# A change to a kernel

A Trainium2 kernel in raw Bass. Each change is traced through the code before it is run; then its result is given, and at the end why.

## The inputs

From the reference program:

~~~python
kernel_name = 'mk_flamingo_gated_d2_seqx_r8_f9cc7d'
~~~

The reference program's inputs, by name, type and shape:

~~~text
x: float32 [16, 64, 128]
ctx_1024: float32 [16, 64, 128]
fside_1xSxS2_0: float32 [1, 64, 64]
mask_BxS2_bk0: bool [16, 64]
g_xattn: float32 [2]
g_ffn: float32 [2]
L0_xattn_Wq: float32 [128, 128]
L0_xattn_bq: float32 [128]
L0_xattn_Wk: float32 [128, 128]
L0_xattn_bk: float32 [128]
L0_xattn_Wv: float32 [128, 128]
L0_xattn_bv: float32 [128]
L0_xattn_Wo: float32 [128, 128]
L0_xattn_bo: float32 [128]
L0_ffn_gate_w: float32 [8, 128]
L0_ffn_shared_gate: float32 [256, 128]
L0_ffn_shared_up: float32 [256, 128]
L0_ffn_shared_down: float32 [128, 256]
L0_ffn_r_gate: float32 [8, 256, 128]
L0_ffn_r_up: float32 [8, 256, 128]
L0_ffn_r_down: float32 [8, 128, 256]
L1_xattn_in_proj_w: float32 [384, 128]
L1_xattn_in_proj_b: float32 [384]
L1_xattn_out_proj_w: float32 [128, 128]
L1_xattn_out_proj_b: float32 [128]
L1_ffn_wi_w: float32 [512, 128]
L1_ffn_wo_w: float32 [128, 512]
L1_ffn_lora_As: float32 [8, 16, 128]
L1_ffn_lora_Bs: float32 [8, 512, 16]
L1_ffn_top_k_indices: int32 [2]
L1_ffn_top_k_values: float32 [2]
~~~

## The kernel

This version passes the check below. Parts that the changes do not touch are left out, as marked.

~~~python
from contextlib import ExitStack
import concourse.bass as bass
from concourse import mybir
F32 = mybir.dt.float32
BF16 = mybir.dt.bfloat16
U32 = mybir.dt.uint32
I32 = mybir.dt.int32
ALU = mybir.AluOpType
ACT = mybir.ActivationFunctionType
AX = mybir.AxisListType
B, S, D = 16, 64, 128
H, DK = 16, 8
T = B * S
P = 128
TILES = T // P
CH = 2
TPC = TILES // CH
TC = T // CH
PIECES = 4
TPP = TILES // PIECES
PAIRS = B // 2
UNITS = PAIRS * 2
HH = H // 2
# ... lines 24 to 29 stand in the diff
RANK, TOPK = 16, 2
SCALE = DK ** -0.5
EPS = 1e-5
NEG = -3.4028234663852886e38
WK, WV, BK, BV, BQ = 0, D, 2 * D, 2 * D + 1, 2 * D + 2
WQ, WO, WGATE = 2 * D + 3, 3 * D + 3, 4 * D + 3
# ... lines 36 to 42 stand in the diff
    return bass.AP(ap.tensor, ap.offset, [list(d) for d in ap.ap] + [[0, n]])
def mid_bcast(ap, n):
# ... lines 45 to 58 stand in the diff
        cst = sb("cst", [P, CONST_COLS])
        cstb = sb("cstb", [P, 2 * P], BF16)
        row = sb("row", [P, ROW_COLS])
        wsh = sb("wsh", [P, 3 * F])
        wgu = sb("wgu", [P, E * 2 * F])
        wdn = sb("wdn", [P, E * 2 * D])
        wf1 = sb("wf1", [P, 2 * F1])
# ... lines 66 to 71 stand in the diff
        xres = [xr[0], xr[1], xr[0], xr[1], xr[0]]
        xb = sb("xb", [P, TILES, D])
        xn = sb("xn", [P, TILES, D])
        xnT = sb("xnT", [P, T])
# ... lines 76 to 79 left out
        rstd = sb("rstd", [P, TILES])
        nmr = sb("nmr", [P, TILES])
        KT = sb("KT", [P, T])
# ... lines 83 to 89 stand in the diff
        Pe = sb("Pe", [P, 3, HH * S])
        mx = sb("mx", [P, 4, HH])
# ... lines 92 to 95 left out
        hsT = big[:, 0:2 * T].rearrange("p (f t) -> p f t", f=2)
        XS = big[:, 2 * T:2 * T + SLOT_TILES * ROW].rearrange("p (j c) -> p j c", c=ROW)
# ... lines 98 to 104 left out
        eq = sb("eq", [P, TILES, E])
        wv = sb("wv", [P, TILES, E])
        lmax = sb("lmax", [P, TILES])
        fmx = sb("fmx", [P, TILES])
        oh = sb("oh", [P, TILES, E], BF16)
        th = sb("th", [P, TILES])
        score = sb("score", [P, TILES])
        cmp8 = sb("cmp8", [P, E, 8])
        nt = sb("nt", [P, E])
        nt8 = sb("nt8", [P, E, 8])
        base = sb("base", [P, E])
        endt = sb("endt", [P, E])
        sl = sb("sl", [P, TILES, E])
        slo = sb("slo", [P, TILES, E])
        slotf = sb("slotf", [P, TILES])
        slot = sb("slot", [P, TILES], U32)
# ... lines 121 to 126 stand in the diff
        o = o + SLOT_TILES * D + T
        hr = big[:, o:o + 2 * F].rearrange("p (a f) -> p a f", a=2)
        hrT = big[:, o + 2 * F:o + 4 * F].rearrange("p (a f) -> p a f", a=2)
        ident = cst[:, ID:ID + P]
        onesx = cst[:, ONESX:ONESX + 64].rearrange("p (a c) -> p a c", a=2)
        tri, ones_bf = cstb[:, 0:P], cstb[:, P:2 * P]
# ... lines 133 to 140 stand in the diff
        s_kp, s_kt, s_vp, s_ve, s_qp, s_qt = map(sem, ("s_kp", "s_kt", "s_vp", "s_ve", "s_qp", "s_qt"))
        s_ve_, s_pow, s_nmr, s_xnv, s_xna, s_xT, s_xnT = map(
            sem, ("s_var", "s_pow", "s_nmr", "s_xnv", "s_xna", "s_xT", "s_xnT"))
        s_S, s_add, s_mx, s_sub, s_exp, s_T, s_pt, s_av, s_oT, s_op, s_res = map(
            sem, ("s_S", "s_add", "s_mx", "s_sub", "s_exp", "s_T", "s_pt", "s_av", "s_oT", "s_op", "s_res"))
        s_bm = sem("s_bm")
        s_lg, s_lmax, s_th, s_oh, s_pre, s_slot, s_te, s_xs = map(
            sem, ("s_lg", "s_lmax", "s_th", "s_oh", "s_pre", "s_slot", "s_te", "s_xs"))
        s_shp, s_sht, s_shh, s_sdn, s_shr = map(sem, ("s_shp", "s_sht", "s_shh", "s_sdn", "s_shr"))
        s_t1, s_xsT, s_gu, s_rt, s_rh, s_t2, s_hT, s_y, s_ys = map(
# ... lines 151 to 161 stand in the diff
            return slice(c * TPC, (c + 1) * TPC)
        def cols(c, n=TC):
            return slice(c * n, (c + 1) * n)
# ... lines 165 to 168 left out
        def bank3(i, n):
            return bank[i][:, 0:n * (512 // n)].rearrange("p (a b) -> p a b", a=n)
        @block.sync
        def _(sp):
            for c in range(CH):
                sp.dma_start(xr[0][:, tiles(c), :], x_in.rearrange("(i p) d -> p i d", p=P)[:, tiles(c), :])\
                    .then_inc(d_x, 16)
# ... lines 176 to 185 stand in the diff
                m = mask[r:r + 1, :]
                sp.dma_start(msk[S * r:S * r + S, :, :],
                             bass.AP(m.tensor, m.offset, [[0, S], [2 * S, PAIRS], [1, S]])).then_inc(d_bm, 16)
            sp.dma_start(wf1[:, :], ffn1).then_inc(d_f1, 16)
            sp.wait_ge(s_T, UNITS)
            sp.dma_start(xs[:, :, D:ROW].bitcast(U32), tok_ids.rearrange("p (i c) -> p i c", c=4)).then_inc(d_tok, 16)
            sp.wait_ge(d_top, 16)
            sp.wait_ge(s_S, UNITS)
            for k in range(TOPK):
                i = sp.value_load(tki[0:1, k:k + 1], min_val=0, max_val=E - 1)
# ... lines 196 to 210 stand in the diff
                    .then_inc(d_yg, 16)
            for c in range(CH):
                sp.wait_ge(s_fin, c + 1)
                sp.dma_start(out.rearrange("(i p) d -> p i d", p=P)[:, tiles(c), :], xres[4][:, tiles(c), :])\
                    .then_inc(d_out, 16)
            sp.wait_ge(d_out, 16 * CH)
        @block.gpsimd
        def _(pool):
            links = [0]
            def link(ins):
                links[0] += 1
                ins.then_inc(g_chain, 1)
                pool.wait_ge(g_chain, links[0])
# ... lines 224 to 230 left out
            def residual_base(layer, c):
# ... lines 232 to 236 left out
                pool.tensor_tensor(xb[:, tiles(c), :], xres[2 * layer][:, tiles(c), :],
                                   mid_bcast(bo[:, :], TPC), ALU.add).then_inc(s_xb, 1)
            for c in range(CH):
# ... lines 240 to 246 stand in the diff
            for c in range(CH):
                residual_base(0, c)
            for a in range(PIECES):
# ... lines 250 to 260 stand in the diff
                                        out_offset=bass.IndirectOffsetOnAxis(ap=XS.bitcast(U32)[:, j, D:D + 1], axis=0),
                                        in_=ys[:, j, :], in_offset=None,
                                        bounds_check=T - 1, oob_is_err=False).then_inc(d_yscat, 16)
# ... lines 264 to 278 left out
        def _(act):
            act.dma_start(cst[:, :], consts).then_inc(d_cst, 16)
            act.dma_start(wat[0][:, :], att0).then_inc(d_att0, 16)
            act.dma_start(cstb[:, :].bitcast(mybir.dt.uint16), constb).then_inc(d_cst, 16)
            act.wait_ge(d_row, 16)
            act.activation(tg[:, :], row[:, GATES:GATES + 4], ACT.Tanh).then_inc(s_tg, 1)
            def k_evac(layer):
# ... lines 286 to 294 stand in the diff
                for i in range(a * TPP + (q + 1) % 2, (a + 1) * TPP):
                    ins = act.activation(xn[:, i, :], xres[q][:, i, :], ACT.Identity,
                                         bias=nmr[:, i:i + 1], scale=rstd[:, i:i + 1])
                ins.then_inc(s_xna, 1)
            def xnT_evac(q, a):
                act.wait_ge(s_xT, PIECES * q + a + 1)
                act.activation(xnT[:, cols(a, TPP * P)], bank[XT_BANK[q][a]][:, 0:TPP * P], ACT.Copy).then_inc(s_xnT, 1)
            def shared_tanh(n):
                act.wait_ge(s_shp, n + 1)
# ... lines 304 to 309 stand in the diff
                    act.wait_ge(s_h1, s - 1)
                act.activation(r1[:, s % 2, :], bank[2 * (s % 3) + 1][:, :], ACT.Relu).then_inc(s_r1, 1)
            def attention(layer):
                for u in range(UNITS + 1):
# ... lines 314 to 319 left out
                    if u >= 1:
                        w = u - 1
                        act.wait_ge(s_T, U)
                        act.activation(PT[:, 4 * (w % 2):4 * (w % 2) + 4, cols(w // 2, P)],
                                       bank3(2 + w % 2, 4), ACT.Copy).then_inc(s_pt, 1)
                    q = 2 * layer + 1
                    if u == 11:
                        normalise(q, 0)
                    if u == 14:
# ... lines 329 to 363 stand in the diff
                    act.wait_ge(s_t1, j + 1)
                    if j >= 2:
                        act.wait_ge(s_gu, j - 1)
                    act.activation(xsT[:, j % 2, :], bank[j % 2][:, 0:P], ACT.Copy).then_inc(s_xsT, 1)
# ... lines 368 to 389 left out
        def _(dve):
            links = [0]
            def link(ins):
                links[0] += 1
                ins.then_inc(v_chain, 1)
                dve.wait_ge(v_chain, links[0])
# ... lines 396 to 410 left out
            def normalise(q, c):
                mean_rstd(q, 2 * c, 2)
                for a in (2 * c, 2 * c + 1):
                    i = a * TPP
                    dve.tensor_scalar(xn[:, i, :], xres[q][:, i, :], mv[:, i, 0:1], rstd[:, i:i + 1],
                                      ALU.subtract, ALU.mult).then_inc(s_xnv, 1)
            def bias_cols(layer):
                dve.tensor_scalar(bvb[:, :], ident, 0.0, wat[layer][:, BV:BV + 1], ALU.mult, ALU.add).then_inc(s_bvb, 1)
            def bias_out(layer):
                dve.wait_ge(s_ob, layer + 1)
                link(dve.tensor_tensor(bo[:, :], bank[OB_BANK[layer]][:, 0:D], row[:, (BO0, BO1)[layer]:(BO0, BO1)[layer] + D],
                                       ALU.add))
                dve.tensor_scalar(bo[:, :], bo[:, :], tg[:, layer:layer + 1], None, ALU.mult).then_inc(s_bo, 1)
            def v_evac(layer):
                for c in range(CH):
                    dve.wait_ge(s_vp, CH * layer + c + 1)
                    src = bank[V_BANK[layer][c]][:, :].rearrange("p (b a e d) -> p b a e d", b=HH, a=4, e=2)
                    for r in range(2):
                        for e in range(2):
                            o = (2 * e + r) * DK
                            ins = dve.tensor_copy(
                                Vx[S * r:S * r + S, c * HH:(c + 1) * HH, e::2, o:o + DK], src[S * r:S * r + S, :, :, e, :])
                    ins.then_inc(s_ve, 1)
# ... lines 434 to 460 left out
            def residual(layer, a):
                dve.wait_ge(s_op, PAIRS * layer + TPP * (a + 1))
                dve.wait_ge(s_xb, CH * layer + a // 2 + 1)
                dve.scalar_tensor_tensor(out=xres[2 * layer + 1][:, piece(a), :],
                                         in0=bank[6][:, 0:TPP * D].rearrange("p (i d) -> p i d", i=TPP),
                                         scalar=tg[:, layer:layer + 1], in1=xb[:, piece(a), :],
# ... lines 467 to 472 stand in the diff
                    unit(layer, 2 * bp)
                    if bp in (5, 7):
# ... lines 475 to 480 left out
                norm(layer, 6)
                residual(layer, 2)
# ... lines 483 to 491 stand in the diff
                dve.wait_ge(s_sht, n + 1)
                link(dve.scalar_tensor_tensor(out=gac[:, n % 2, :], in0=tnh[:, n % 2, :], scalar=1.0,
                                              in1=bank[g][:, :], op0=ALU.add, op1=ALU.mult))
                dve.scalar_tensor_tensor(out=hsT[:, f, cols(c)], in0=gac[:, n % 2, :], scalar=0.5,
                                         in1=bank[up][:, :], op0=ALU.mult, op1=ALU.mult).then_inc(s_shh, 1)
            def ffn1_step(s):
# ... lines 498 to 502 left out
                dve.scalar_tensor_tensor(out=h1T[:, f, cols(c)], in0=r1[:, s % 2, :], scalar=row[:, TOPV + 1:TOPV + 2],
                                         in1=r0[:, s % 2, :], op0=ALU.mult, op1=ALU.add).then_inc(s_h1, 1)
            for c in range(CH):
                dve.wait_ge(d_x, 32)
                stats(0, 2 * c, 2)
            dve.wait_ge(d_cst, 32)
# ... lines 509 to 521 stand in the diff
            dve.wait_ge(s_tg, 1)
# ... lines 523 to 567 stand in the diff
            for j in range(SLOT_TILES + 2):
                if j < SLOT_TILES:
# ... lines 570 to 575 left out
                    dve.scalar_tensor_tensor(out=hr[:, j % 2, :], in0=gac[:, j % 2, 0:F], scalar=0.5,
                                             in1=g[:, F:2 * F], op0=ALU.mult, op1=ALU.mult).then_inc(s_rh, 1)
                if j >= 2:
# ... lines 579 to 584 stand in the diff
                    dve.wait_ge(d_f1, 16)
                dve.tensor_tensor(weff[:, k, :], bank[4 + k][:, :], wf1[:, 0:F1], ALU.add).then_inc(s_we, 1)
            for c in range(CH):
                dve.wait_ge(d_yg, 32)
                dve.scalar_tensor_tensor(out=xres[2][:, tiles(c), :], in0=yg[:, tiles(c), :], scalar=tg[:, 2:3],
                                         in1=xb[:, tiles(c), :], op0=ALU.mult, op1=ALU.add).then_inc(s_res, 1)
# ... lines 591 to 598 left out
            for c in range(CH):
                dve.wait_ge(s_dn, c + 1)
                dve.scalar_tensor_tensor(out=xres[4][:, tiles(c), :], in0=bank3(6 + c, TPC), scalar=tg[:, 3:4],
                                         in1=xres[3][:, tiles(c), :], op0=ALU.mult, op1=ALU.add).then_inc(s_fin, 1)
        @block.tensor
        def _(pe):
            def mm(o, l, r, first=True, last=True, **k):
# ... lines 606 to 612 stand in the diff
                    for n in range(HH):
                        b = c * HH + n
                        for r in range(2):
                            o = bank[V_BANK[layer][c]][S * r:S * r + S, n * S:(n + 1) * S]
                            ins = mm(o.rearrange("p (a d) -> p a d", d=DK), ctxT[:, b * S:(b + 1) * S], wvt[:, r])
                    ins.then_inc(s_vp, 1)
            def out_bias(layer):
                pe.wait_ge(s_bvb, layer + 1)
                mm(bank[OB_BANK[layer]][:, 0:D], bvb[:, :], wat[layer][:, WO:WO + D]).then_inc(s_ob, 1)
            def xn_transpose(q, a):
                n = PIECES * q + a + 1
                if q % 2:
                    if a:
                        pe.wait_ge(s_xnT, n - 1)
                else:
                    pe.wait_ge(s_xnv, PIECES * (q // 2) + a + 1)
                pe.wait_ge(s_xna, n)
                for k in range(TPP):
                    ins = pe.transpose(bank[XT_BANK[q][a]][:, k * P:(k + 1) * P], xn[:, a * TPP + k, :], ident)
                ins.then_inc(s_xT, 1)
# ... lines 633 to 637 left out
            def scores(layer, u):
                U = UNITS * layer + u
                bp, hh = u // 2, u % 2
                if u >= 2:
                    if layer == 0:
                        pe.wait_ge(s_sub, U - 1)
                    else:
# ... lines 645 to 652 stand in the diff
                pe.wait_ge(s_exp, U + 1)
                if U >= 2:
                    pe.wait_ge(s_pt, U - 1)
                for m in range(4):
                    ins = pe.transpose(bank[2 + u % 2][:, m * P:(m + 1) * P], Pe[:, u % 3, m * P:(m + 1) * P], ident)
                ins.then_inc(s_T, 1)
# ... lines 659 to 676 left out
            def out_proj(layer, bp):
                pe.wait_ge(s_oT, PAIRS * layer + bp + 1)
                if bp % TPP == 0 and bp:
                    pe.wait_ge(s_res, (0, RES_L1)[layer] + bp // TPP)
                k = bp % TPP
                mm(bank[6][:, k * D:(k + 1) * D], oT[:, bp * P:(bp + 1) * P], wat[layer][:, WO:WO + D]).then_inc(s_op, 1)
            def attention(layer, step):
                q = 2 * layer + 1
                if layer == 1:
                    pe.wait_ge(d_kx, 16 * H)
                for c in range(CH):
                    pe.wait_ge(s_ve, CH * layer + c + 1)
                for bp in range(PAIRS + 1):
                    if bp % (PAIRS // CH) == 0 and bp < PAIRS:
# ... lines 691 to 700 stand in the diff
                        if bp >= 1:
                            transposes(layer, 2 * bp - 2 + hh)
# ... lines 703 to 706 left out
                    if bp == 7:
                        xn_transpose(q, 0)
                xn_transpose(q, 1)
# ... lines 710 to 719 stand in the diff
            v_proj(0)
            pe.wait_ge(d_cst, 32)
# ... lines 722 to 727 left out
            pe.wait_ge(s_bo, 1)
            def shared_up(n):
                c, f = n // 2, n % 2
                if n == 0:
# ... lines 732 to 742 stand in the diff
                ins.then_inc(s_shp, 1)
            def ffn1_up(s):
                c, f = s // FB1, s % FB1
                pe.wait_ge(s_xnT, PIECES * 3 + 2 * c + 2)
# ... lines 747 to 749 left out
                if s == 1:
                    pe.wait_ge(s_pt, 2 * UNITS)
                if s == 2:
                    pe.wait_ge(s_oT, 2 * PAIRS)
                if s >= 3:
                    pe.wait_ge(s_h1, s - 2)
# ... lines 756 to 808 stand in the diff
                if 1 <= j <= SLOT_TILES:
                    w = j - 1
                    e = pe.value_load(teo[0:1, w:w + 1], min_val=0, max_val=(E - 1) * 2 * D)
# ... lines 812 to 816 left out
                if 2 <= j <= SLOT_TILES + 1:
# ... lines 818 to 821 left out
                    for f in range(2):
                        ins = pe.transpose(bank[4 + w % 2][:, f * P:(f + 1) * P], hr[:, w % 2, f * P:(f + 1) * P], ident)
                    ins.then_inc(s_t2, 1)
                if j >= 3:
# ... lines 826 to 829 left out
                        pe.wait_ge(s_ys, w - 1)
                    for f in range(2):
# ... lines 832 to 837 stand in the diff
                r = slice(32 * k, 32 * k + RANK)
                mm(bank[4 + k][:, :], lor[r, 0:D], lor[r, D:D + F1]).then_inc(s_wl, 1)
# ... lines 840 to 844 left out
            for s in range(2, CH * FB1 + 1):
# ... lines 846 to 850 left out
                if s >= 1 and (s - 1) % FB1 == FB1 - 1:
                    c = (s - 1) // FB1
                    pe.wait_ge(s_h1, (c + 1) * FB1)
                    for i in range(TPC):
                        t = c * TPC + i
                        for f in range(FB1):
                            ins = mm(bank[6 + c][:, i * D:(i + 1) * D], h1T[:, f, t * P:(t + 1) * P],
# ... lines 858 to 864 stand in the diff
        return v.reshape(-1, 1)
    wi, bi = a["L1_xattn_in_proj_w"], a["L1_xattn_in_proj_b"]
    consts = np.zeros((P, CONST_COLS), np.float32)
    consts[:, ID:ID + P] = np.eye(P)
    for p in range(P):
        for e in range(2):
# ... lines 871 to 887 stand in the diff
        "ctx_in": a["ctx_1024"].reshape(T, D).T,
        "att0": np.concatenate([a["L0_xattn_Wk"].T, a["L0_xattn_Wv"].T, col(a["L0_xattn_bk"]), col(a["L0_xattn_bv"]),
# ... lines 890 to 904 left out
        "lora": np.concatenate([a["L1_ffn_lora_As"], a["L1_ffn_lora_Bs"].transpose(0, 2, 1)], 2),
        "topi": a["L1_ffn_top_k_indices"].reshape(1, TOPK),
# ... lines 907 to 913 stand in the diff
    import concourse.bacc as _bacc
    from concourse import mybir as _mybir
# ... lines 916 to 922 left out
        args.append(nc.dram_tensor(name, a.shape, _mybir.dt.from_np(a.dtype), kind="ExternalInput").ap())
# ... lines 924 to 927 left out
~~~

## The check

Each version is built for the chip and then run in the instruction-level simulator with its race detector on. The run must end, and the outputs must be finite and agree with the reference within bounds. A version can fail by a data race, a semaphore race, a deadlock, NaN or inf, wrong values, a read of memory that it has not written, or a refusal by the build. The simulator fills memory that was never written with NaN and refuses most reads of bytes that still belong to an earlier tile.

## Change 1, to the kernel above

~~~diff
--- before.py
+++ after.py
@@ -24,6 +24,8 @@
 HP = H // 2
 E, F = 8, 256
 SLOT_TILES = TILES + E - 1
+ROW_TILES = E * TILES + SLOT_TILES - TILES
+GROUPS = [(0, 4), (4, 6), (6, 8)]
 ROW = D + 4
 F1 = 512
 FB1 = F1 // P
@@ -36,7 +38,8 @@
 ATT_COLS = 4 * D + 3 + E
 ID, ONESX, W8, THR, TRI8, JT = 0, 128, 192, 200, 208, 272
 HM = JT + 16
-CONST_COLS = HM + H
+REG, JP = HM + H // 2, HM + H // 2 + E
+CONST_COLS = JP + 16
 BO0, BO1, GATES, TOPV = 0, D, 2 * D, 2 * D + 4
 ROW_COLS = 2 * D + 4 + TOPK
 def last_bcast(ap, n):
@@ -45,14 +48,14 @@
     dims = [list(d) for d in ap.ap]
     return bass.AP(ap.tensor, ap.offset, dims[:1] + [[0, n]] + dims[1:])
 def build(nc, x_in, ctx_in, att0, att1, consts, constb, rows, shared, rgu, rdn, ffn1, lora, topi,
-          bias, mask, tok_ids, slot_init, out):
+          bias, mask, tok_ids, empty_in, out):
     with ExitStack() as ctx:
         def sb(name, shape, dt=F32):
             return ctx.enter_context(nc.sbuf_tensor(name, shape, dt))
         def sem(name):
             return ctx.enter_context(nc.semaphore(name))
         bank = [ctx.enter_context(nc.psum_tensor(f"bank{i}", [P, 512], F32)) for i in range(8)]
-        xs_dram = nc.dram_tensor("sorted_rows", [SLOT_TILES * P, ROW], F32).ap()
+        xs_dram = nc.dram_tensor("sorted_rows", [ROW_TILES * P, ROW], F32).ap()
         y_dram = nc.dram_tensor("routed_rows", [T, D], F32).ap()
         ctxT = sb("ctxT", [P, T])
         wat = [sb("wat0", [P, ATT_COLS]), sb("wat1", [P, ATT_COLS])]
@@ -66,6 +69,7 @@
         tki = sb("tki", [1, TOPK], I32)
         msk = sb("msk", [P, PAIRS, S], mybir.dt.uint8)
         bia = sb("bia", [P, S])
+        empty = sb("empty", [P, ROW])
         bm = wsh[:, 0:PAIRS * S].rearrange("p (a k) -> p a k", a=PAIRS)
         tg = sb("tg", [P, 4])
         xr = [sb(f"xr{i}", [P, TILES, D]) for i in range(2)]
@@ -83,7 +87,7 @@
         QT = sb("QT", [P, T])
         lor = QT[:, 0:D + F1]
         oT = sb("oT", [P, T])
-        Kx = sb("Kx", [P, H, T])
+        Kx = sb("Kx", [P, HH, T])
         Vx = sb("Vx", [P, B, HP, 32])
         Sa = sb("Sa", [P, 2, HH * S])
         Sx = sb("Sx", [P, 2, HH * S])
@@ -121,6 +125,10 @@
         tej = sb("tej", [1, SLOT_TILES, E])
         tef = sb("tef", [1, SLOT_TILES])
         teo = sb("teo", [1, SLOT_TILES], I32)
+        tbj = sb("tbj", [1, SLOT_TILES, E])
+        tbf = sb("tbf", [1, SLOT_TILES])
+        row0f = sb("row0f", [1, SLOT_TILES])
+        row0 = sb("row0", [1, SLOT_TILES], I32)
         xs = Pe[:, :, :].rearrange("p a b -> p (a b)")[:, 0:TILES * ROW].rearrange("p (i c) -> p i c", c=ROW)
         tnh, gac = Sa, Sx
         xsT = sb("xsT", [P, 2, P])
@@ -133,8 +141,9 @@
         d_ctx, d_att0, d_att1, d_x, d_cst, d_row = map(sem, ("d_ctx", "d_att0", "d_att1", "d_x", "d_cst", "d_row"))
         d_sh, d_rgu, d_rdn, d_f1, d_bm, d_top, d_lora = map(
             sem, ("d_sh", "d_rgu", "d_rdn", "d_f1", "d_bm", "d_top", "d_lora"))
-        d_tok, d_init, d_kx, d_scat, d_xs, d_yscat, d_yg, d_out = map(
-            sem, ("d_tok", "d_init", "d_kx", "d_scat", "d_xs", "d_yscat", "d_yg", "d_out"))
+        d_empty, d_tok, d_init, d_kx, d_scat, d_yscat, d_yg, d_out = map(
+            sem, ("d_empty", "d_tok", "d_init", "d_kx", "d_scat", "d_yscat", "d_yg", "d_out"))
+        d_xs = [sem(f"d_xs{i}") for i in range(SLOT_TILES // 3)]
         s_zv, s_nh, s_kx0, s_kx1, s_kxa = map(sem, ("s_zv", "s_nh", "s_kx0", "s_kx1", "s_kxa"))
         v_chain, a_chain, g_chain = sem("v_chain"), sem("a_chain"), sem("g_chain")
         s_tg, s_bvb, s_ob, s_bo, s_xb = map(sem, ("s_tg", "s_bvb", "s_ob", "s_bo", "s_xb"))
@@ -151,11 +160,13 @@
             sem, ("s_t1", "s_xsT", "s_gu", "s_rt", "s_rh", "s_t2", "s_hT", "s_y", "s_ys"))
         s_wl, s_we, s_z, s_r1, s_h1, s_dn, s_fin = map(
             sem, ("s_wl", "s_we", "s_z", "s_r1", "s_h1", "s_dn", "s_fin"))
-        XT_BANK = [(4, 5, 6, 7), (7,) * 4, (0, 1, 4, 5), (7,) * 4]
-        V_BANK, Q_BANK = [(2, 3), (5, 0)], [(0, 1), (2, 3)]
+        XT_BANK = [(4, 5, 6, 7), (7,) * 4, (3, 6, 7, 0), (7,) * 4]
+        K_BANK, V_BANK, Q_BANK = [(0, 1), (0, 1)], [(2, 3), (0, 1)], [(0, 1), (4, 5)]
         OB_BANK = (2, 2)
-        SH_BANKS = [(0, 1), (2, 3), (5, 6), (7, 0)]
-        ACT_HEADS = 6
+        SH_BANKS = [(0, 1), (3, 5), (0, 1), (6, 7)]
+        SD_BANK = (3, 5)
+        LG_BANK = (2, 4, 2)
+        ACT_HEADS = 3
         RES_X2, RES_L1 = PIECES, PIECES + CH
         block = ctx.enter_context(nc.Block())
         def tiles(c):
@@ -176,10 +187,14 @@
             sp.dma_start(ctxT[:, :], ctx_in).then_inc(d_ctx, 16)
             sp.dma_start(row[:, :], bass.AP(rows.tensor, rows.offset, [[0, P], [1, ROW_COLS]])).then_inc(d_row, 16)
             sp.dma_start(tki[:, :], topi).then_inc(d_top, 16)
-            sp.dma_start(xs_dram, slot_init).then_inc(d_init, 16)
+            sp.dma_start(empty[:, :], empty_in).then_inc(d_empty, 16)
             sp.dma_start(wsh[:, :], shared).then_inc(d_sh, 16)
             sp.dma_start(wgu[:, :], rgu).then_inc(d_rgu, 16)
             sp.dma_start(wdn[:, :], rdn).then_inc(d_rdn, 16)
+            sp.wait_ge(d_empty, 16)
+            e = empty[:, :]
+            sp.dma_start(xs_dram.rearrange("(k p) c -> p k c", p=P),
+                         bass.AP(e.tensor, e.offset, [list(e.ap[0]), [0, ROW_TILES], [1, ROW]])).then_inc(d_init, 16)
             sp.dma_start(wat[1][:, :], att1).then_inc(d_att1, 16)
             for r in range(2):
                 sp.dma_start(bia[S * r:S * r + S, :], bias).then_inc(d_bm, 16)
@@ -196,15 +211,15 @@
                 sp.dma_start(lor[32 * k:32 * k + RANK, :], lora[bass.ds(i, 1), :, :].rearrange("a r n -> (a r) n"))\
                     .then_inc(d_lora, 16)
             sp.wait_ge(d_scat, 16 * TILES)
-            for n in range(5):
-                sp.dma_start(XS[:, 3 * n:3 * n + 3, :],
-                             xs_dram[3 * n * P:(3 * n + 3) * P, :].rearrange("(j p) c -> p j c", p=P))\
-                    .then_inc(d_xs, 16)
+            sp.wait_ge(s_te, 1)
+            for j in range(SLOT_TILES):
+                first = sp.value_load(row0[0:1, j:j + 1], min_val=0, max_val=(ROW_TILES - 1) * P)
+                sp.dma_start(XS[:, j, :], xs_dram[bass.ds(first, P), :]).then_inc(d_xs[j // 3], 16)
             sp.wait_ge(s_S, UNITS)
             sp.wait_ge(s_kt, 2 * CH)
             for h in range(H):
                 r = slice(h * DK, (h + 1) * DK)
-                sp.dma_start(Kx[r, h, :], KT[r, :]).then_inc(d_kx, 16)
+                sp.dma_start(Kx[r, h % HH, :], KT[r, :]).then_inc(d_kx, 16)
             sp.wait_ge(d_yscat, 16 * SLOT_TILES)
             for c in range(CH):
                 sp.dma_start(yg[:, tiles(c), :], y_dram.rearrange("(i p) d -> p i d", p=P)[:, tiles(c), :])\
@@ -240,7 +255,7 @@
                 rstd_of(0, 2 * c, 2)
             pool.wait_ge(d_cst, 32)
             pool.wait_ge(s_kt, 2)
-            for h in range(H):
+            for h in range(HH):
                 pool.tensor_tensor(Kx[:, h, cols(1)], KT[:, cols(1)],
                                    bass.AP(cst[:, HM + h:HM + h + 1].tensor, cst[:, HM + h:HM + h + 1].offset,
                                            [list(cst[:, HM + h:HM + h + 1].ap[0]), [0, TC]]), ALU.mult).then_inc(s_kx1, 1)
@@ -250,11 +265,13 @@
                 rstd_of(1, a, 1)
             pool.wait_ge(d_init, 16)
             pool.wait_ge(d_tok, 16)
-            pool.wait_ge(s_slot, 1)
-            pool.wait_ge(s_xs, 1)
-            for i in range(TILES):
-                pool.indirect_dma_start(out=xs_dram, out_offset=bass.IndirectOffsetOnAxis(ap=slot[:, i:i + 1], axis=0),
-                                        in_=xs[:, i, :], in_offset=None).then_inc(d_scat, 16)
+            for g, (t0, t1) in enumerate(GROUPS):
+                pool.wait_ge(s_slot, g + 1)
+                pool.wait_ge(s_xs, g + 1)
+                for i in range(t0, t1):
+                    pool.indirect_dma_start(out=xs_dram,
+                                            out_offset=bass.IndirectOffsetOnAxis(ap=slot[:, i:i + 1], axis=0),
+                                            in_=xs[:, i, :], in_offset=None).then_inc(d_scat, 16)
             for j in range(SLOT_TILES):
                 pool.wait_ge(s_ys, j + 1)
                 pool.indirect_dma_start(out=y_dram,
@@ -286,9 +303,9 @@
                 for c in range(CH):
                     act.wait_ge(s_kp, CH * layer + c + 1)
                     if layer == 1 and c == 0:
-                        act.wait_ge(s_kx0, H - ACT_HEADS)
-                        act.wait_ge(s_kx1, H)
-                    act.activation(KT[:, cols(c)], bank[(0, 3)[layer] + c][:, :], ACT.Identity,
+                        act.wait_ge(s_kx0, HH - ACT_HEADS)
+                        act.wait_ge(s_kx1, HH)
+                    act.activation(KT[:, cols(c)], bank[K_BANK[layer][c]][:, :], ACT.Identity,
                                    bias=wat[layer][:, BK:BK + 1]).then_inc(s_kt, 1)
             def normalise(q, a):
                 act.wait_ge(s_nmr, stat_count(q, a))
@@ -304,6 +321,10 @@
                 if n >= 2:
                     act.wait_ge(s_shh, n - 1)
                 act.activation(tnh[:, n % 2, :], bank[SH_BANKS[n][0]][:, :], ACT.Tanh, scale=0.5).then_inc(s_sht, 1)
+            def score_tanh(g):
+                w = slice(*GROUPS[g])
+                act.wait_ge(s_lmax, g + 1)
+                act.activation(th[:, w], lmax[:, w], ACT.Tanh, scale=0.5).then_inc(s_th, 1)
             def relu1(s):
                 act.wait_ge(s_z, s + 1)
                 if s >= 2:
@@ -329,35 +350,41 @@
                         xnT_evac(q, 0)
                     if u == 15:
                         normalise(q, 1)
-                step = shared_tanh if layer == 0 else relu1
                 xnT_evac(q, 1)
-                step(0)
-                normalise(q, 2)
-                step(1)
-                xnT_evac(q, 2)
-                normalise(q, 3)
-                xnT_evac(q, 3)
+                if layer == 0:
+                    shared_tanh(0)
+                    normalise(q, 2)
+                    score_tanh(0)
+                    xnT_evac(q, 2)
+                    normalise(q, 3)
+                    shared_tanh(1)
+                    score_tanh(1)
+                    shared_tanh(2)
+                    xnT_evac(q, 3)
+                    score_tanh(2)
+                    shared_tanh(3)
+                else:
+                    relu1(0)
+                    normalise(q, 2)
+                    relu1(1)
+                    xnT_evac(q, 2)
+                    normalise(q, 3)
+                    xnT_evac(q, 3)
             k_evac(0)
             act.wait_ge(d_cst, 32)
             act.wait_ge(s_kt, 1)
             for a in (0, 1):
                 normalise(0, a)
-            for h in range(ACT_HEADS):
-                hd = (h % 3) + 5 if h < 3 else (h % 3) + 13
-                act.activation(Kx[:, hd, cols(0)], KT[:, cols(0)], ACT.Copy, scale=cst[:, HM + hd:HM + hd + 1])\
+            for h in range(HH - ACT_HEADS, HH):
+                act.activation(Kx[:, h, cols(0)], KT[:, cols(0)], ACT.Copy, scale=cst[:, HM + h:HM + h + 1])\
                     .then_inc(s_kxa, 1)
-                if h == 2:
-                    for a in (0, 1):
-                        xnT_evac(0, a)
-                    for a in (2, 3):
-                        normalise(0, a)
+            for a in (0, 1):
+                xnT_evac(0, a)
+            for a in (2, 3):
+                normalise(0, a)
             for a in (2, 3):
                 xnT_evac(0, a)
             attention(0)
-            act.wait_ge(s_lmax, 1)
-            act.activation(th[:, :], lmax[:, :], ACT.Tanh, scale=0.5).then_inc(s_th, 1)
-            shared_tanh(2)
-            shared_tanh(3)
             k_evac(1)
             for j in range(SLOT_TILES + 2):
                 if j < SLOT_TILES:
@@ -467,6 +494,46 @@
                                          op0=ALU.mult, op1=ALU.add).then_inc(s_res, 1)
                 dve.wait_ge(s_res, (0, RES_L1)[layer] + a + 1)
                 stats(2 * layer + 1, a, 1)
+            def pick(g):
+                t0, t1 = GROUPS[g]
+                w, n = slice(t0, t1), t1 - t0
+                lg = bank[LG_BANK[g]][:, 0:n * E].rearrange("p (i e) -> p i e", e=E)
+                dve.wait_ge(s_lg, g + 1)
+                dve.tensor_reduce(lmax[:, w], lg, AX.X, ALU.max).then_inc(s_lmax, 1)
+                dve.wait_ge(s_lmax, g + 1)
+                link(dve.tensor_tensor(eq[:, w, :], lg, last_bcast(lmax[:, w], E), ALU.is_equal))
+                link(dve.tensor_tensor(wv[:, w, :], eq[:, w, :], mid_bcast(cst[:, W8:W8 + E], n), ALU.mult))
+                link(dve.tensor_reduce(fmx[:, w], wv[:, w, :], AX.X, ALU.max))
+                dve.tensor_tensor(oh[:, w, :], wv[:, w, :], last_bcast(fmx[:, w], E), ALU.is_equal).then_inc(s_oh, 1)
+                dve.wait_ge(s_th, g + 1)
+                link(dve.tensor_scalar(score[:, w], th[:, w], 0.5, 0.5, ALU.mult, ALU.add))
+                dve.tensor_tensor(xs[:, w, 0:D], xn[:, w, :], last_bcast(score[:, w], D), ALU.mult).then_inc(s_xs, 1)
+            def place(g):
+                t0, t1 = GROUPS[g]
+                w, n = slice(t0, t1), t1 - t0
+                pre = bank[LG_BANK[g]][:, 64:64 + n * E].rearrange("p (i e) -> p i e", e=E)
+                dve.wait_ge(s_pre, g + 1)
+                link(dve.tensor_tensor(sl[:, w, :], pre, mid_bcast(cst[:, REG:REG + E], n), ALU.add))
+                link(dve.tensor_tensor(slo[:, w, :], sl[:, w, :], oh[:, w, :], ALU.mult))
+                link(dve.tensor_reduce(slotf[:, w], slo[:, w, :], AX.X, ALU.add))
+                dve.tensor_copy(slot[:, w], slotf[:, w]).then_inc(s_slot, 1)
+            def tile_table():
+                cnt = bank[LG_BANK[2]][0:1, 128:128 + E]
+                link(dve.tensor_tensor(cmp8[0:1, :, :], last_bcast(cnt, 8), mid_bcast(cst[0:1, THR:THR + 8], E), ALU.is_gt))
+                link(dve.tensor_reduce(nt[0:1, :], cmp8[0:1, :, :], AX.X, ALU.add))
+                link(dve.tensor_tensor(nt8[0:1, :, :], mid_bcast(nt[0:1, :], E),
+                                       cst[0:1, TRI8:TRI8 + 64].rearrange("p (a b) -> p a b", a=E), ALU.mult))
+                link(dve.tensor_reduce(endt[0:1, :], nt8[0:1, :, :], AX.X, ALU.add))
+                link(dve.tensor_tensor(tej[:, :, :], mid_bcast(endt[0:1, :], SLOT_TILES),
+                                       last_bcast(cst[0:1, JT:JT + SLOT_TILES], E), ALU.is_le))
+                link(dve.tensor_reduce(tef[:, :], tej[:, :, :], AX.X, ALU.add))
+                link(dve.tensor_tensor(tbj[:, :, :], tej[:, :, :], mid_bcast(nt[0:1, :], SLOT_TILES), ALU.mult))
+                link(dve.tensor_reduce(tbf[:, :], tbj[:, :, :], AX.X, ALU.add))
+                link(dve.tensor_scalar(teo[:, :], tef[:, :], float(E - 1), float(2 * D), ALU.min, ALU.mult))
+                link(dve.scalar_tensor_tensor(out=row0f[:, :], in0=tbf[:, :], scalar=-float(P),
+                                              in1=cst[0:1, JP:JP + SLOT_TILES], op0=ALU.mult, op1=ALU.add))
+                dve.scalar_tensor_tensor(out=row0[:, :], in0=tef[:, :], scalar=float(T),
+                                         in1=row0f[:, :], op0=ALU.mult, op1=ALU.add).then_inc(s_te, 1)
             def attention(layer, step):
                 q = 2 * layer + 1
                 for bp in range(PAIRS):
@@ -483,9 +550,23 @@
                 step(0)
                 norm(layer, 7)
                 mean_rstd(q, 2, 1)
+                if layer == 0:
+                    pick(0)
                 residual(layer, 3)
-                step(1)
+                if layer == 0:
+                    place(0)
+                else:
+                    step(1)
                 mean_rstd(q, 3, 1)
+                if layer == 0:
+                    step(1)
+                    pick(1)
+                    place(1)
+                    step(2)
+                    pick(2)
+                    place(2)
+                    tile_table()
+                    step(3)
             def shared_step(n):
                 c, f = n // 2, n % 2
                 g, up = SH_BANKS[n]
@@ -509,13 +590,11 @@
             dve.wait_ge(d_att0, 16)
             bias_cols(0)
             normalise(0, 0)
-            mine = [h for h in range(H) if h not in (5, 6, 7, 13, 14, 15)]
             dve.wait_ge(s_kt, 1)
-            for n, h in enumerate(mine):
+            for h in range(HH - ACT_HEADS):
                 dve.tensor_scalar(Kx[:, h, cols(0)], KT[:, cols(0)], cst[:, HM + h:HM + h + 1], None, ALU.mult)\
                     .then_inc(s_kx0, 1)
-                if n == 4:
-                    normalise(0, 1)
+            normalise(0, 1)
             dve.wait_ge(s_zv, 1)
             v_evac(0)
             q_evac(0)
@@ -523,45 +602,12 @@
             dve.wait_ge(d_row, 16)
             bias_out(0)
             attention(0, shared_step)
-            dve.wait_ge(s_lg, 1)
-            lg = bank[4][:, 0:TILES * E].rearrange("p (i e) -> p i e", e=E)
-            dve.tensor_reduce(lmax[:, :], lg, AX.X, ALU.max).then_inc(s_lmax, 1)
-            dve.wait_ge(s_lmax, 1)
-            link(dve.tensor_tensor(eq[:, :, :], lg, last_bcast(lmax[:, :], E), ALU.is_equal))
-            link(dve.tensor_tensor(wv[:, :, :], eq[:, :, :], mid_bcast(cst[:, W8:W8 + E], TILES), ALU.mult))
-            link(dve.tensor_reduce(fmx[:, :], wv[:, :, :], AX.X, ALU.max))
-            dve.tensor_tensor(oh[:, :, :], wv[:, :, :], last_bcast(fmx[:, :], E), ALU.is_equal).then_inc(s_oh, 1)
-            dve.wait_ge(s_th, 1)
-            link(dve.tensor_scalar(score[:, :], th[:, :], 0.5, 0.5, ALU.mult, ALU.add))
-            dve.tensor_tensor(xs[:, :, 0:D], xn[:, :, :], last_bcast(score[:, :], D), ALU.mult).then_inc(s_xs, 1)
-            dve.wait_ge(s_pre, 1)
-            link(dve.tensor_tensor(cmp8[:, :, :], last_bcast(bank[2][:, 0:E], 8), mid_bcast(cst[:, THR:THR + 8], E),
-                                   ALU.is_gt))
-            link(dve.tensor_reduce(nt[:, :], cmp8[:, :, :], AX.X, ALU.add))
-            link(dve.tensor_tensor(nt8[:, :, :], mid_bcast(nt[:, :], E),
-                                   cst[:, TRI8:TRI8 + 64].rearrange("p (a b) -> p a b", a=E), ALU.mult))
-            link(dve.tensor_reduce(base[:, :], nt8[:, :, :], AX.X, ALU.add))
-            link(dve.scalar_tensor_tensor(out=sl[:, :, :], in0=mid_bcast(base[:, :], TILES), scalar=float(P),
-                                          in1=bank[1][:, 0:TILES * E].rearrange("p (i e) -> p i e", e=E),
-                                          op0=ALU.mult, op1=ALU.add))
-            link(dve.tensor_tensor(slo[:, :, :], sl[:, :, :], oh[:, :, :], ALU.mult))
-            link(dve.tensor_reduce(slotf[:, :], slo[:, :, :], AX.X, ALU.add))
-            dve.tensor_copy(slot[:, :], slotf[:, :]).then_inc(s_slot, 1)
-            link(dve.tensor_tensor(endt[:, :], base[:, :], nt[:, :], ALU.add))
-            link(dve.tensor_tensor(tej[:, :, :], mid_bcast(endt[0:1, :], SLOT_TILES),
-                                   last_bcast(cst[0:1, JT:JT + SLOT_TILES], E), ALU.is_le))
-            link(dve.tensor_reduce(tef[:, :], tej[:, :, :], AX.X, ALU.add))
-            dve.tensor_scalar(teo[:, :], tef[:, :], float(E - 1), float(2 * D), ALU.min, ALU.mult).then_inc(s_te, 1)
-            shared_step(2)
-            shared_step(3)
             for c in range(CH):
                 dve.wait_ge(s_sdn, c + 1)
-                dve.scalar_tensor_tensor(out=xb[:, tiles(c), :], in0=bank3((2, 3)[c], TPC), scalar=tg[:, 2:3],
+                dve.scalar_tensor_tensor(out=xb[:, tiles(c), :], in0=bank3(SD_BANK[c], TPC), scalar=tg[:, 2:3],
                                          in1=xres[1][:, tiles(c), :], op0=ALU.mult, op1=ALU.add).then_inc(s_shr, 1)
             dve.wait_ge(d_att1, 16)
             bias_cols(1)
-            v_evac(1)
-            bias_out(1)
             dve.wait_ge(d_bm, 64)
             link(dve.tensor_scalar(bm[:, :, :], msk[:, :, :], NEG, None, ALU.mult))
             link(dve.tensor_tensor(bm[:, :, :], bm[:, :, :], mid_bcast(bia[:, :], PAIRS), ALU.add))
@@ -579,6 +625,8 @@
                     w = j - 2
                     dve.wait_ge(s_y, w + 1)
                     dve.tensor_copy(ys[:, w, :], bank[6 + w % 2][:, 0:D]).then_inc(s_ys, 1)
+            v_evac(1)
+            bias_out(1)
             for k in range(TOPK):
                 dve.wait_ge(s_wl, k + 1)
                 if k == 0:
@@ -606,7 +654,7 @@
                 return pe.matmul(o, l, r, start=first, stop=last, **k)
             def k_proj(layer):
                 for c in range(CH):
-                    mm(bank[(0, 3)[layer] + c][:, :], wat[layer][:, WK:WK + D], ctxT[:, cols(c)]).then_inc(s_kp, 1)
+                    mm(bank[K_BANK[layer][c]][:, :], wat[layer][:, WK:WK + D], ctxT[:, cols(c)]).then_inc(s_kp, 1)
             def v_proj(layer):
                 wvt = wat[layer][:, WV:WV + D].rearrange("p (a r d) -> p r a d", r=2, d=DK)
                 for c in range(CH):
@@ -645,8 +693,10 @@
                         pe.wait_ge(s_add, u - 1)
                 for r in range(2):
                     b = 2 * bp + r
+                    w = slice(hh * P // 2, (hh + 1) * P // 2)
                     ins = mm(bank[u % 2][S * r:S * r + S, :].rearrange("p (h k) -> p h k", h=HH),
-                             QT[:, b * S:(b + 1) * S], Kx[:, HH * hh:HH * (hh + 1), b * S:(b + 1) * S])
+                             QT[w, b * S:(b + 1) * S], Kx[w, :, b * S:(b + 1) * S],
+                             tile_position=(hh * P // 2, S * r))
                 ins.then_inc(s_S, 1)
             def transposes(layer, u):
                 U = UNITS * layer + u
@@ -691,10 +741,10 @@
                         c = bp // (PAIRS // CH)
                         pe.wait_ge(s_qt, CH * layer + c + 1)
                         if layer == 0 and c == 0:
-                            pe.wait_ge(s_kx0, H - ACT_HEADS)
+                            pe.wait_ge(s_kx0, HH - ACT_HEADS)
                             pe.wait_ge(s_kxa, ACT_HEADS)
                         if layer == 0 and c == 1:
-                            pe.wait_ge(s_kx1, H)
+                            pe.wait_ge(s_kx1, HH)
                     for hh in range(2):
                         if bp < PAIRS:
                             scores(layer, 2 * bp + hh)
@@ -710,10 +760,12 @@
                 step(0)
                 values(layer, 7)
                 out_proj(layer, 6)
-                step(1)
+                if layer == 0:
+                    logits(0)
+                else:
+                    step(1)
+                out_proj(layer, 7)
                 xn_transpose(q, 2)
-                out_proj(layer, 7)
-                return q
             pe.wait_ge(d_ctx, 16)
             pe.wait_ge(d_att0, 16)
             k_proj(0)
@@ -732,11 +784,11 @@
                     pe.wait_ge(d_sh, 16)
                     pe.wait_ge(s_sub, UNITS)
                 if n == 1:
-                    pe.wait_ge(s_pt, UNITS)
+                    pe.wait_ge(s_oT, PAIRS)
                 if n == 2:
-                    pe.wait_ge(s_oT, PAIRS)
+                    pe.wait_ge(s_shh, 1)
                 if n == 3:
-                    pe.wait_ge(s_shh, 1)
+                    pe.wait_ge(s_xnT, 2 * PIECES)
                 pe.wait_ge(s_xnT, PIECES + 2 * c + 2)
                 for k in range(2):
                     ins = mm(bank[SH_BANKS[n][k]][:, :], wsh[:, k * F + f * P:k * F + (f + 1) * P], xnT[:, cols(c)])
@@ -756,53 +808,66 @@
                 for k in range(TOPK):
                     ins = mm(bank[2 * (s % 3) + k][:, :], weff[:, k, f * P:(f + 1) * P], xnT[:, cols(c)])
                 ins.then_inc(s_z, 1)
+            def logits(g):
+                t0, t1 = GROUPS[g]
+                if g == 0:
+                    pe.wait_ge(s_pt, UNITS)
+                if g == 1:
+                    pe.wait_ge(s_oT, PAIRS - 1)
+                if g == 2:
+                    pe.wait_ge(s_slot, 1)
+                pe.wait_ge(s_xnT, PIECES + t1 // TPP)
+                for i in range(t0, t1):
+                    ins = mm(bank[LG_BANK[g]][:, (i - t0) * E:(i - t0 + 1) * E], xnT[:, i * P:(i + 1) * P],
+                             wat[0][:, WGATE:WGATE + E])
+                ins.then_inc(s_lg, 1)
+            def ranks(g):
+                t0, t1 = GROUPS[g]
+                n = t1 - t0
+                flat = lambda ap: ap.rearrange("p i e -> p (i e)")
+                pre = bank[LG_BANK[g]][:, 64:64 + n * E]
+                pe.wait_ge(s_oh, g + 1)
+                ins = mm(pre, tri, flat(oh[:, t0:t1, :]), skip_group_check=True)
+                for s in range(1, n):
+                    ins = mm(pre[:, s * E:n * E], ones_bf, flat(oh[:, t0:t1 - s, :]), first=False, skip_group_check=True)
+                for i in range(t0):
+                    ins = mm(pre.rearrange("p (i e) -> p i e", e=E), ones_bf, mid_bcast(oh[:, i, :], n),
+                             first=False, skip_group_check=True)
+                if g == len(GROUPS) - 1:
+                    for i in range(TILES):
+                        ins = mm(bank[LG_BANK[g]][:, 128:128 + E], ones_bf, oh[:, i, :], first=(i == 0), last=(i == TILES - 1))
+                ins.then_inc(s_pre, 1)
             attention(0, shared_up)
-            def logits(i):
-                return mm(bank[4][:, i * E:(i + 1) * E], xnT[:, i * P:(i + 1) * P], wat[0][:, WGATE:WGATE + E])
-            for a in range(PIECES):
-                if a == 3:
-                    xn_transpose(1, 3)
-                pe.wait_ge(s_xnT, PIECES + a + 1)
-                for i in range(a * TPP, (a + 1) * TPP):
-                    ins = logits(i)
-            ins.then_inc(s_lg, 1)
+            ranks(0)
+            shared_up(1)
+            logits(1)
+            xn_transpose(1, 3)
+            ranks(1)
             shared_up(2)
-            pe.wait_ge(s_oh, 1)
-            pe.wait_ge(s_shh, 2)
-            mm(bank[1][:, 0:TILES * E], tri, oh[:, :, :].rearrange("p i e -> p (i e)"), skip_group_check=True)
-            for s in range(1, TILES):
-                mm(bank[1][:, s * E:TILES * E], ones_bf, oh[:, 0:TILES - s, :].rearrange("p i e -> p (i e)"),
-                   first=False, skip_group_check=True)
-            for i in range(TILES):
-                ins = mm(bank[2][:, 0:E], ones_bf, oh[:, i, :], first=(i == 0), last=(i == TILES - 1))
-            ins.then_inc(s_pre, 1)
+            logits(2)
             shared_up(3)
+            ranks(2)
             for c in range(CH):
                 pe.wait_ge(s_shh, (2, 4)[c])
-                pe.wait_ge(s_slot, 1)
                 for i in range(TPC):
                     t = c * TPC + i
                     for f in range(2):
-                        ins = mm(bank[2 + c][:, i * D:(i + 1) * D], hsT[:, f, t * P:(t + 1) * P],
+                        ins = mm(bank[SD_BANK[c]][:, i * D:(i + 1) * D], hsT[:, f, t * P:(t + 1) * P],
                                  wsh[:, 2 * F + f * D:2 * F + (f + 1) * D], first=(f == 0), last=(f == 1))
                 ins.then_inc(s_sdn, 1)
             pe.wait_ge(d_att1, 16)
-            pe.wait_ge(s_shr, CH)
-            pe.wait_ge(s_te, 1)
+            pe.wait_ge(s_shh, 3)
             k_proj(1)
-            v_proj(1)
-            out_bias(1)
             pe.wait_ge(d_rgu, 16)
             pe.wait_ge(d_rdn, 16)
-            pe.wait_ge(s_ve, 2 * CH)
-            pe.wait_ge(s_bo, 2)
+            pe.wait_ge(s_te, 1)
             pe.wait_ge(s_kt, 2 * CH)
             pe.wait_ge(s_shr, CH)
             first_col = {}
             for j in range(SLOT_TILES + 3):
                 if j < SLOT_TILES:
                     if j % 3 == 0:
-                        pe.wait_ge(d_xs, 16 * 5 if j else 16 * 5)
+                        pe.wait_ge(d_xs[j // 3], 48)
                     if j >= 2:
                         pe.wait_ge(s_xsT, j - 1)
                     pe.transpose(bank[j % 2][:, 0:P], XS[:, j, 0:D], ident).then_inc(s_t1, 1)
@@ -832,6 +897,8 @@
                         ins = mm(bank[6 + w % 2][:, 0:D], hrT[:, w % 2, f * P:(f + 1) * P],
                                  wdn[:, bass.ds(e + f * D, D)], first=(f == 0), last=(f == 1))
                     ins.then_inc(s_y, 1)
+            v_proj(1)
+            out_bias(1)
             pe.wait_ge(d_lora, 32)
             pe.wait_ge(s_hT, SLOT_TILES)
             for k in range(TOPK):
@@ -858,7 +925,7 @@
                                      wf1[:, F1 + f * D:F1 + (f + 1) * D], first=(f == 0), last=(f == FB1 - 1))
                     ins.then_inc(s_dn, 1)
 _ORDER = ["x_in", "ctx_in", "att0", "att1", "consts", "constb", "rows", "shared", "rgu", "rdn", "ffn1", "lora",
-          "topi", "bias", "mask", "tok_ids", "slot_init"]
+          "topi", "bias", "mask", "tok_ids", "empty_in"]
 def pack(a):
     import numpy as np
     def col(v):
@@ -871,17 +938,19 @@
             o = ONESX + 32 * e + (2 * e + p // S) * DK
             consts[p, o:o + DK] = 1.0
     consts[:, W8:W8 + E] = np.arange(E, 0, -1)
+    consts[:, REG:REG + E] = np.arange(E) * T
+    consts[:, JP:JP + 16] = np.arange(16) * P
     consts[:, THR:THR + 8] = np.arange(8) * P
-    consts[:, TRI8:TRI8 + 64] = np.tril(np.ones((E, E)), -1).reshape(-1)
+    consts[:, TRI8:TRI8 + 64] = np.tril(np.ones((E, E))).reshape(-1)
     consts[:, JT:JT + 16] = np.arange(16)
-    consts[np.arange(P), HM + np.arange(P) // DK] = 1.0
+    consts[np.arange(P), HM + np.arange(P) % (P // 2) // DK] = 1.0
     one = 0x3F80
     constb = np.full((P, 2 * P), one, np.uint16)
     constb[:, 0:P] = np.triu(np.ones((P, P)), 1).astype(np.uint16) * one
     tok = np.zeros((P, TILES, 4), np.uint32)
     tok[:, :, 0] = np.arange(TILES)[None, :] * P + np.arange(P)[:, None]
-    init = np.zeros((SLOT_TILES * P, ROW), np.uint32)
-    init[:, D] = 4 * T + np.arange(SLOT_TILES * P)
+    init = np.zeros((P, ROW), np.uint32)
+    init[:, D] = 4 * T + np.arange(P)
     pad = np.zeros((D, E), np.float32)
     return {
         "x_in": a["x"].reshape(T, D),
@@ -907,7 +976,7 @@
         "bias": a["fside_1xSxS2_0"][0],
         "mask": a["mask_BxS2_bk0"],
         "tok_ids": tok.reshape(P, TILES * 4),
-        "slot_init": init.view(np.float32),
+        "empty_in": init.view(np.float32),
     }
 def kernel(**inputs):
     import numpy as _np
~~~

### Trace

1. Inventory, in diff order.
- Constants: `ROW_TILES` = 64 + 15 - 8 = 71 and `GROUPS`. `REG` = 296, `JP` = 304, `CONST_COLS` = 320.
- Buffers: `xs_dram` grows to 71 tiles; `empty`, `tbj`, `tbf`, `row0f` and `row0` are new; `Kx` is halved to 8 head slots.
- Semaphores: `d_empty` is new, and `d_xs` becomes five semaphores.
- Banks: new `K_BANK`, `V_BANK`, `Q_BANK`, `XT_BANK[2]`, `SH_BANKS`, `SD_BANK`, `LG_BANK`. `ACT_HEADS` goes from 6 to 3.
- SP: fills `xs_dram` from `empty`; loads each `XS` tile at a row read from `row0`; layer 1 `Kx` uses `h % HH`.
- Pool: 8 heads, and scatter by group.
- ACT: `score_tanh` is added and the layer 0 tail reordered.
- DVE: `pick`, `place` and `tile_table` replace the single routing block; `v_evac(1)` and `bias_out(1)` move after the expert loop.
- PE: 64-row score matmuls; `logits` and `ranks` by group; `shared_up` waits change; `v_proj(1)` moves.
- `pack`: new constants, and `empty_in`.

2. Do the halved `Kx` and its mask still give per-head scores? `consts[np.arange(P), HM + np.arange(P) % (P // 2) // DK] = 1.0` sets columns 288 to 295. Partition 0 has slot 0, partition 64 slot 0 and partition 127 slot 7. The score for `hh = 1` contracts `QT[w]` with `Kx[w]` over partitions 64..127, so slot 0 there is head 8. Layer 1 writes `Kx[r, h % HH, :]` on the same partitions and slots, leaving zeros elsewhere. The head mapping is right.

3. Do the two row tiles collide in PSUM? The Trainium skill's page on PSUM says that different row tiles may not write one bank at the same time. `hh = 0` is always even `u`, hence bank 0, and `hh = 1` is bank 1. Within one unit the two `r` matmuls share a row tile and write different partition halves. `tile_position=(hh * P // 2, S * r)` agrees with the operands' start partitions, 0 or 64. Closed by `bank[u % 2]`.

4. Head counts: DVE makes `range(HH - ACT_HEADS)`, 5 increments of `s_kx0`; ACT makes heads 5, 6, 7, 3 increments of `s_kxa`; Pool makes 8 of `s_kx1`. The waits ask for 5, 3 and 8. They agree.

5. Is the row table in range? With `TRI8` now including the diagonal, `endt` is the inclusive sum of tiles. `tef` counts experts finished at tile j, and `tbf` sums their tiles. `row0 = tef*1024 + j*128 - tbf*128`. With one tile per expert, j = 0 gives 0, j = 3 gives 3072, and j = 14 gives 8192 + 6*128 = 8960. The limit is 70*128 = 8960. Unused rows carry ids of at least 4096, so the bounds check drops them. `teo` and `row0f` are linked before the last write increments `s_te`, which SP awaits. Each `d_xs[j // 3]` receives 3 x 16 = 48, and the wait is 48. No fault in the indexing.

6. Can `pick(0)` overwrite `Pe`, which `xs` aliases, while it is still read? `pick(0)` waits `s_lg >= 1`; `logits(0)` on PE waits `s_pt` to 16, which ACT reaches only after all 16 transpose groups. Tiles 0..3 of `xs` therefore land after the last `Pe` read by PE. The token-id DMA touches columns D:ROW only.

7. Bank 2 is shared by `logits(0)`, `ranks(0)`, `logits(2)` and `ranks(2)`. `ranks(g)` waits `s_oh`, set after the linked `eq` that reads `lg`. `logits(2)` waits `s_slot >= 1`, after `place(0)` has read `pre`. These are ordered.

8. Now the layer 0 tail has new orders on three engines, so the waits are run by hand.
- PE: `shared_up(0)`, `values(7)`, `out_proj(6)`, `logits(0)`, `out_proj(7)`, `xn_transpose(1,2)`, `ranks(0)`, `shared_up(1)`, `logits(1)`, `xn_transpose(1,3)`, `ranks(1)`, `shared_up(2)`, `logits(2)`, `shared_up(3)`, `ranks(2)`.
- ACT: `shared_tanh(0)`, `normalise(1,2)`, `score_tanh(0)`, `xnT_evac(1,2)`, `normalise(1,3)`, `shared_tanh(1)`, `score_tanh(1)`, `shared_tanh(2)`, `xnT_evac(1,3)`, `score_tanh(2)`, `shared_tanh(3)`.
- DVE: `step(0)`, `norm(0,7)`, `mean_rstd(1,2,1)`, `pick(0)`, `residual(0,3)`, `place(0)`, `mean_rstd(1,3,1)`, `step(1)`, `pick(1)`, `place(1)`, `step(2)` and on.

9. First trip: `shared_up(0)` needs `s_xnT >= 4 + 0 + 2 = 6`. Four pieces of q = 0 and pieces 0 and 1 of q = 1 make 6. `shared_tanh(0)` gets `s_shp` 1, and DVE `step(0)` runs. `pick(0)` needs `s_th` 1, which follows `normalise(1,2)`, fed by the earlier `mean_rstd`. `out_proj(7)` needs `s_oT` 8 from `norm(0,7)`, also earlier. `xn_transpose(1,2)` needs `s_xnT >= 6` and `s_xna >= 7`; both come. `ranks(0)` lets `place(0)` go, then `mean_rstd(1,3,1)` feeds `normalise(1,3)`. No block so far.

10. Middle trip: `shared_up(1)` has c = 0, so `s_xnT >= 6` and `s_oT >= 8` hold; `shared_tanh(1)` sees `s_shp` 2 and DVE `step(1)` runs. `logits(1)` needs `s_xnT >= 4 + 6 // 2 = 7`, supplied by `xnT_evac(1,2)`. `pick(1)` gets `s_th` 2 from `score_tanh(1)`. `xn_transpose(1,3)` needs `s_xnT` 7 and `s_xna` 8; both hold, and it raises `s_xT` to 8. `ranks(1)` gets `s_oh` 2.

11. Last trip: what does `shared_up(2)` need? `c, f = n // 2, n % 2` gives c = 1, and `pe.wait_ge(s_xnT, PIECES + 2 * c + 2)` asks for 8. The printed increment is `.then_inc(s_xnT, 1)` in `xnT_evac`, one per piece. After `xnT_evac(1,2)` the count is 7, and the eighth is `xnT_evac(1,3)`. ACT reaches that only after `shared_tanh(2)`, whose `act.wait_ge(s_shp, n + 1)` asks for 3. The third `s_shp` increment is at the end of `shared_up(2)`. PE waits for ACT's next item while ACT waits for PE's current one.

12. Could anything break the cycle? `s_shp` can come only from `shared_up`, called in order 0, 1, 2, 3; PE has issued two. The `PIECES * q + a + 1` counts used by `xn_transpose` and `xnT_evac` fit exactly one `s_xnT` increment per piece, so no spare eighth appears. ACT's queue is strict FIFO by the PSUM page of the Trainium skill, so `xnT_evac(q, 3)` cannot pass the blocked tanh. In the earlier text `xnT_evac(q, 3)` closed `attention(0)` before `shared_tanh(2)`; the new order swaps them. DVE then stalls in `step(2)` on `s_sht`.

13. Remaining places, such as layer 1 in banks 0 and 1 and the later `v_proj(1)`, lie beyond the stall. Bank 3 and bank 5 for `shared_up(1)` are freed by `s_pt` 16 and `s_oT` 8; the lines of `values` that name its banks are left out. No earlier race was found in the printed lines.

14. Weighing: the cycle between `shared_up(2)` on PE and `shared_tanh(2)` on ACT holds on every schedule and stands before any output is written. The forecast is a hang in the layer 0 tail.

Verdict before the run: it deadlocks (chance of passing: 3 in 100).

### Result

The version deadlocked.

~~~text
DeadlockException: Deadlock detected!
simulate(): machine quiescent with 25 timeline(s) still parked — deadlock:
  core 0 I-102: parked on SemWait { wait: SyncWait { sync_type: semaphore, id: 117, ant_name: Some("d_scat"), wait_mode: sem_ge_imm, wait_value: Some(128), wait_reg: None }, receive_overhead_ns: 0 }
  core 0 I-1241: parked on SemWait { wait: SyncWait { sync_type: semaphore, id: 173, ant_name: Some("s_sht"), wait_mode: sem_ge_imm, wait_value: Some(3), wait_reg: None }, receive_overhead_ns: 7 }
  core 0 I-2155: parked on SemWait { wait: SyncWait { sync_type: semaphore, id: 151, ant_name: Some("s_xnT"), wait_mode: sem_ge_imm, wait_value: Some(8), wait_reg: None }, receive_overhead_ns: 29 }
[cut]
~~~

## Trying a fix

Steps 11 and 12 found this. I-1241's `s_sht` 3 is DVE in `shared_step(2)`, I-2155's `s_xnT` 8 is PE in `shared_up(2)`, and I-102's `d_scat` 128 is SP awaiting scatters. ACT must evacuate piece 3 before `shared_tanh(2)`; PE's data need forbids the reverse.

~~~diff
--- before.py
+++ after.py
@@ -360,6 +360,6 @@
                     shared_tanh(1)
                     score_tanh(1)
+                    xnT_evac(q, 3)
                     shared_tanh(2)
-                    xnT_evac(q, 3)
                     score_tanh(2)
                     shared_tanh(3)
~~~

`xn_transpose(1, 3)` precedes `shared_up(2)` on PE and needs only `s_xnT` 7 and `s_xna` 8, so `xnT_evac(q, 3)` can raise the count to 8. `score_tanh(2)` still follows `shared_tanh(2)`, as DVE's `step(2)` before `pick(2)` needs. No count changes. The risk is a fault hidden behind the stall, in the reassigned banks or the moved `v_proj(1)`, where several waits are left out; the printed orders look sound. Chance of passing: 82 in 100.

The patched version passed the check.

The run confirms that restoring the order of `xnT_evac(q, 3)` and `shared_tanh(2)` removes the deadlock, and that no second fault showed in the simulator; the patched version was not run on a chip. The patch cures the cycle with no added wait. It gives up only the placing of `shared_tanh(2)` ahead of the last evacuation; the grouped routing, the new banks and the moved `v_proj(1)` stay.

## Why change 1 failed

The rule is that an in-order queue reaches a wait's producer only after everything ahead of it, so no item ahead may need what that wait holds back. It rests on the code's own waits and on the PSUM page of the Trainium skill, which gives ScalarE a strict FIFO queue. Before the change, `attention(0)` on ACT ended with `xnT_evac(q, 3)`, and `shared_tanh(2)` came after it. A chip running these waits would hang too (not run).

The trace in hindsight. The forecast was right, and steps 11 and 12 decided it. Step 13 left the banks of `values` open because those lines are left out. Since the patched version passed with only the ACT reorder, the simulator saw no race there, nor in the later parts beyond the stall, which says nothing about the chip.

To carry over. When a change interleaves steps on several in-order engine queues, write out each queue's new order and check that every awaited count can be reached from items ahead of the items it blocks.
